# Deformable-convolution corner sums: four-step ScalarE and VectorE interpolation replaced by one VectorE multiply and one reduce, weights kept in PSUM, signals thinned

A Trainium2 kernel in raw Bass, reviewed for correctness before it was run.

## The reference

~~~python
import numpy as np
import jax
import jax.numpy as jnp
def _softmax(x, axis=-1):
    return jax.nn.softmax(x, axis=axis)
def _gelu(x):
    return jax.nn.gelu(x, approximate=True)
def _silu(x):
    return jax.nn.silu(x)
def _sigmoid(x):
    return jax.nn.sigmoid(x)
def _layernorm(x, axis=-1, eps=1e-05):
    m = jnp.mean(x, axis=axis, keepdims=True)
    v = jnp.var(x, axis=axis, keepdims=True)
    return (x - m) / jnp.sqrt(v + eps)
def _scatter_add(tgt, idx, src, axis=0):
    return tgt.at[idx].add(src)
def _segment_sum(src, seg, n):
    return jax.ops.segment_sum(src, seg, n)
kernel_name = 'mk_conv_preact_d2_conv_nchw256_r2_2fc7af'
def setup_inputs(seed: int=0):
    np.random.seed(seed)
    _w = jnp.asarray
    def _rec_inputs():
        import jax
        import jax.numpy as jnp
        _gk = jax.random.key(seed)
        x = 1.648e-05 + 1 * jax.random.normal(jax.random.fold_in(_gk, 1), (4, 128, 48, 48), jnp.float32)
        return x
    x = _rec_inputs()
    def _L0_conv_setup():
        import jax, jax.numpy as jnp
        import numpy as np
        from jax import lax
        B, CHI, CHO, H, W = (4, 128, 128, 48, 48)
        K = 9
        BN_EPS = 1e-05
        def _bilinear_gather(img, py, px):
            Hin, Win = (img.shape[1], img.shape[2])
            y0 = jnp.floor(py)
            x0 = jnp.floor(px)
            ly = py - y0
            lx = px - x0
            y0i = y0.astype(jnp.int32)
            x0i = x0.astype(jnp.int32)
            def corner(yi, xi, wgt):
                valid = (yi >= 0) & (yi < Hin) & (xi >= 0) & (xi < Win)
                yc = jnp.clip(yi, 0, Hin - 1)
                xc = jnp.clip(xi, 0, Win - 1)
                v = img[:, yc, xc]
                return v * (wgt * valid.astype(wgt.dtype))[None]
            return corner(y0i, x0i, (1 - ly) * (1 - lx)) + corner(y0i, x0i + 1, (1 - ly) * lx) + corner(y0i + 1, x0i, ly * (1 - lx)) + corner(y0i + 1, x0i + 1, ly * lx)
        def _forward(x, w_offset, b_offset, w_conv, b_conv, gamma, beta):
            om = lax.conv_general_dilated(x, w_offset, window_strides=(1, 1), padding=((1, 1), (1, 1)), dimension_numbers=('NCHW', 'OIHW', 'NCHW'))
            om = om + b_offset[None, :, None, None]
            dy = om[:, 0:2 * K:2]
            dx = om[:, 1:2 * K:2]
            mask = jax.nn.sigmoid(om[:, 2 * K:])
            ky, kx = jnp.meshgrid(jnp.arange(3), jnp.arange(3), indexing='ij')
            ky = ky.reshape(K).astype(x.dtype)
            kx = kx.reshape(K).astype(x.dtype)
            hh = jnp.arange(x.shape[2], dtype=x.dtype)
            ww = jnp.arange(x.shape[3], dtype=x.dtype)
            py = dy + (hh[None, :, None] + ky[:, None, None] - 1.0)[None]
            px = dx + (ww[None, None, :] + kx[:, None, None] - 1.0)[None]
            cols = jax.vmap(_bilinear_gather)(x, py, px)
            cols = cols * mask[:, None]
            wk = w_conv.reshape(w_conv.shape[0], w_conv.shape[1], K)
            out = jnp.einsum('bckhw,ock->bohw', cols, wk) + b_conv[None, :, None, None]
            mu = out.mean(axis=(0, 2, 3))
            var = out.var(axis=(0, 2, 3))
            xh = (out - mu[None, :, None, None]) * lax.rsqrt(var + BN_EPS)[None, :, None, None]
            y = gamma[None, :, None, None] * xh + beta[None, :, None, None]
            return jax.nn.relu(y)
        key = jax.random.key(seed)
        k1, k2, k3 = jax.random.split(key, 3)
        x = jax.random.normal(k1, (B, CHI, H, W), dtype=jnp.float32)
        w_offset = jax.random.normal(k2, (3 * K, CHI, 3, 3), dtype=jnp.float32) * 0.01
        b_offset = jnp.zeros((3 * K,), dtype=jnp.float32)
        fan_in = CHI * K
        w_conv = jax.random.normal(k3, (CHO, CHI, 3, 3), dtype=jnp.float32) / np.sqrt(fan_in)
        b_conv = jnp.zeros((CHO,), dtype=jnp.float32)
        gamma = jnp.ones((CHO,), dtype=jnp.float32)
        beta = jnp.zeros((CHO,), dtype=jnp.float32)
        return {'x': x, 'w_offset': w_offset, 'b_offset': b_offset, 'w_conv': w_conv, 'b_conv': b_conv, 'gamma': gamma, 'beta': beta}
    _L0_conv_all = _L0_conv_setup()
    _L0_conv_in = {k: v for k, v in _L0_conv_all.items() if k in ('w_offset', 'b_offset', 'w_conv', 'b_conv', 'gamma', 'beta')}
    del _L0_conv_all
    def _L1_conv_setup():
        import jax, jax.numpy as jnp
        import numpy as np
        STRIDE = (1, 1)
        PADDING = ((1, 1), (1, 1))
        DILATION = (1, 1)
        GROUPS = 1
        key = jax.random.key(seed)
        k1, k2, k3 = jax.random.split(key, 3)
        N, C_in, H, W = (32, 128, 32, 32)
        C_out, kH, kW = (128, 3, 3)
        x = jax.random.normal(k1, (N, C_in, H, W), dtype=jnp.float32)
        fan_in = C_in * kH * kW
        weight = jax.random.normal(k2, (C_out, C_in, kH, kW), dtype=jnp.float32) / np.sqrt(fan_in)
        bias = jax.random.normal(k3, (C_out,), dtype=jnp.float32) * 0.01
        return {'x': x, 'weight': weight, 'bias': bias}
    _L1_conv_all = _L1_conv_setup()
    _L1_conv_in = {k: v for k, v in _L1_conv_all.items() if k in ('weight', 'bias')}
    del _L1_conv_all
    return {'x': x, 'L0_conv_w_offset': _L0_conv_in['w_offset'], 'L0_conv_b_offset': _L0_conv_in['b_offset'], 'L0_conv_w_conv': _L0_conv_in['w_conv'], 'L0_conv_b_conv': _L0_conv_in['b_conv'], 'L0_conv_gamma': _L0_conv_in['gamma'], 'L0_conv_beta': _L0_conv_in['beta'], 'L1_conv_weight': _L1_conv_in['weight'], 'L1_conv_bias': _L1_conv_in['bias']}
def reference(x, L0_conv_w_offset, L0_conv_b_offset, L0_conv_w_conv, L0_conv_b_conv, L0_conv_gamma, L0_conv_beta, L1_conv_weight, L1_conv_bias):
    import jax
    import jax.numpy as jnp
    def _L0_conv_ref(x, w_offset, b_offset, w_conv, b_conv, gamma, beta):
        import jax, jax.numpy as jnp
        import numpy as np
        from jax import lax
        B, CHI, CHO, H, W = (4, 128, 128, 48, 48)
        K = 9
        BN_EPS = 1e-05
        def _bilinear_gather(img, py, px):
            Hin, Win = (img.shape[1], img.shape[2])
            y0 = jnp.floor(py)
            x0 = jnp.floor(px)
            ly = py - y0
            lx = px - x0
            y0i = y0.astype(jnp.int32)
            x0i = x0.astype(jnp.int32)
            def corner(yi, xi, wgt):
                valid = (yi >= 0) & (yi < Hin) & (xi >= 0) & (xi < Win)
                yc = jnp.clip(yi, 0, Hin - 1)
                xc = jnp.clip(xi, 0, Win - 1)
                v = img[:, yc, xc]
                return v * (wgt * valid.astype(wgt.dtype))[None]
            return corner(y0i, x0i, (1 - ly) * (1 - lx)) + corner(y0i, x0i + 1, (1 - ly) * lx) + corner(y0i + 1, x0i, ly * (1 - lx)) + corner(y0i + 1, x0i + 1, ly * lx)
        def _forward(x, w_offset, b_offset, w_conv, b_conv, gamma, beta):
            om = lax.conv_general_dilated(x, w_offset, window_strides=(1, 1), padding=((1, 1), (1, 1)), dimension_numbers=('NCHW', 'OIHW', 'NCHW'))
            om = om + b_offset[None, :, None, None]
            dy = om[:, 0:2 * K:2]
            dx = om[:, 1:2 * K:2]
            mask = jax.nn.sigmoid(om[:, 2 * K:])
            ky, kx = jnp.meshgrid(jnp.arange(3), jnp.arange(3), indexing='ij')
            ky = ky.reshape(K).astype(x.dtype)
            kx = kx.reshape(K).astype(x.dtype)
            hh = jnp.arange(x.shape[2], dtype=x.dtype)
            ww = jnp.arange(x.shape[3], dtype=x.dtype)
            py = dy + (hh[None, :, None] + ky[:, None, None] - 1.0)[None]
            px = dx + (ww[None, None, :] + kx[:, None, None] - 1.0)[None]
            cols = jax.vmap(_bilinear_gather)(x, py, px)
            cols = cols * mask[:, None]
            wk = w_conv.reshape(w_conv.shape[0], w_conv.shape[1], K)
            out = jnp.einsum('bckhw,ock->bohw', cols, wk) + b_conv[None, :, None, None]
            mu = out.mean(axis=(0, 2, 3))
            var = out.var(axis=(0, 2, 3))
            xh = (out - mu[None, :, None, None]) * lax.rsqrt(var + BN_EPS)[None, :, None, None]
            y = gamma[None, :, None, None] * xh + beta[None, :, None, None]
            return jax.nn.relu(y)
        return _forward(x, w_offset, b_offset, w_conv, b_conv, gamma, beta)
    def _L1_conv_ref(x, weight, bias):
        import jax, jax.numpy as jnp
        import numpy as np
        STRIDE = (1, 1)
        PADDING = ((1, 1), (1, 1))
        DILATION = (1, 1)
        GROUPS = 1
        y = jax.lax.conv_general_dilated(x, weight, window_strides=STRIDE, padding=PADDING, rhs_dilation=DILATION, dimension_numbers=('NCHW', 'OIHW', 'NCHW'), feature_group_count=GROUPS)
        return y + bias[None, :, None, None]
    def _gn(v, G=32, eps=1e-05):
        B_, C_, H_, W_ = v.shape
        g = v.reshape(B_, G, C_ // G, H_, W_)
        m = jnp.mean(g, axis=(2, 3, 4), keepdims=True)
        s = jnp.var(g, axis=(2, 3, 4), keepdims=True)
        return ((g - m) / jnp.sqrt(s + eps)).reshape(v.shape)
    def _ln_c(v, eps=1e-06):
        m = jnp.mean(v, axis=1, keepdims=True)
        s = jnp.var(v, axis=1, keepdims=True)
        return (v - m) / jnp.sqrt(s + eps)
    def _ln_t(v, eps=1e-05):
        m = jnp.mean(v, axis=-1, keepdims=True)
        s = jnp.var(v, axis=-1, keepdims=True)
        return (v - m) / jnp.sqrt(s + eps)
    def _to_tokens(v):
        B_, C_, H_, W_ = v.shape
        return v.reshape(B_, C_, H_ * W_).transpose(0, 2, 1)
    def _from_tokens(t, like):
        B_, C_, H_, W_ = like.shape
        return t.transpose(0, 2, 1).reshape(B_, C_, H_, W_)
    x = x + _L0_conv_ref(_gn(x), L0_conv_w_offset, L0_conv_b_offset, L0_conv_w_conv, L0_conv_b_conv, L0_conv_gamma, L0_conv_beta)
    x = x + _L1_conv_ref(_gn(x), L1_conv_weight, L1_conv_bias)
    return x
_drawn_inputs = setup_inputs
def setup_inputs(seed=0):
    import zlib
    import numpy as np
    out = dict(_drawn_inputs(seed))
    spreads = {'L0_conv_b_offset': (0.0, 0.1),
     'L0_conv_b_conv': (0.0, 0.8),
     'L0_conv_gamma': (1.0, 0.2),
     'L0_conv_beta': (0.0, 0.1)}
    factors = {'L1_conv_bias': 8.0}
    for name, (base, spread) in spreads.items():
        noise = np.random.default_rng([zlib.crc32(name.encode()), seed]).standard_normal(out[name].shape)
        drawn = base * np.exp(spread * noise) if base else spread * noise
        out[name] = jnp.asarray(drawn.astype(out[name].dtype))
    for name, factor in factors.items():
        out[name] = (out[name] * factor).astype(out[name].dtype)
    return out
~~~

## The kernel before

This version passed the check below.

Parts that the change does not touch are left out, as marked.

~~~python
import concourse.bass as bass
from concourse import mybir
from contextlib import ExitStack
F32 = mybir.dt.float32
I32 = mybir.dt.int32
ALU = mybir.AluOpType
ACT = mybir.ActivationFunctionType
P = 128
B, H, W = 4, 48, 48
HW = H * W
TAPS = 9
PW = W + 2
TILES = 3
CP = TILES * P
ROWS = CP // W
CHUNKS = HW // CP
ALL = B * CHUNKS
GROUP = 4
EPS = 1e-5
SIDE = H + 1
TABLE = SIDE * SIDE
ROUND = 12582912.0
NEWTON = 3
RSTEPS = 4 + 2 * NEWTON
LERPS = 3 * TILES
STEPS = 6
BY_TILE = (0, ALL - 1)
TAP_SETS = ((0, 1, 2), (3, 4, 5), (6, 7, 8))
LAST_SETS = ((0, 1, 2), (3, 4, 5), (6, 7), (8,))
TILE_ROWS = 3
LERP = 3
LEAD = 4
SUMS, TURNS = 5, 3
IMAGES = 2
def copy_lag(c):
    return 1 if c in BY_TILE else 3
def conv_lag(c):
    return 1 if c in BY_TILE else 2
SPREAD = {3: (0,), 4: (1,), 5: (2,), 6: (3,), 7: (4, 5), 8: (6, 7)}
FIRST_SPREAD = {5: (0, 1), 6: (2, 3), 7: (4, 5), 8: (6, 7)}
LAST_TAPS = (8,)
def offset_taps(c, i):
    if c == 0 and i < 3:
        return 1, tuple(range(3 * i, 3 * i + 3))
    if i == 0 and c + 1 < ALL:
        return c + 1, LAST_TAPS
    spread = SPREAD if c else FIRST_SPREAD
    if c + 2 < ALL and i in spread:
        return c + 2, spread[i]
    return None, ()
def turn_place(n):
    return (0, 3) if n == 1 else (n - 1, 1)
def index_place(n):
    return (0, 4) if n == 1 else (n - 1, 2)
def items(c):
    if c not in BY_TILE:
        return [[(k, t) for t in range(TILES)] for k in range(TAPS)]
    return [[(k, t) for k in taps] for t in range(TILES) for taps in (LAST_SETS if (c, t) == (ALL - 1, TILES - 1) else TAP_SETS)]
def first_item(c):
    return sum(len(items(i)) for i in range(c))
def all_items():
    return [(c, i) for c in range(ALL) for i in range(len(items(c)))]
def last_use(c, unit):
    return next(i for i, units in enumerate(items(c)) if unit in units)
def part_count(c):
    return c + 2
def pos_step(part):
    return part * STEPS + 1
def landed(c, i):
    return 16 * sum(len(items(e)[i]) for e in range(c + 1) if i < len(items(e)))
BANDS = 4
BR = H // BANDS
BP = BR * W
HB = BP // 2
HALF = W // 2
INV_EXTRA = (1, 3)
XN_PARTS = 3
X0 = (0, 1, 2, 4, CHUNKS)
BAND_ORDER = (1, 0, 3, 2)
MIX = 4
def build(nc, x_d, tab_d, woff_d, wconv_d, w1_d, boff_d, par_d, grid_d, out_d):
    with ExitStack() as ctx:
        def sb(name, shape, dt=F32):
            return ctx.enter_context(nc.sbuf_tensor(name, shape, dt))
        def ps(name):
            return ctx.enter_context(nc.psum_tensor(name, [P, 512], F32))
        def sem(name):
            return ctx.enter_context(nc.semaphore(name))
# ... lines 89 to 92 left out
        mixed = g[:].rearrange("p k t q c -> p (k t q c)")[:, 0:MIX * PW * HALF].rearrange("p (m r w) -> p m r w", m=MIX, w=HALF)
        acc = sb("acc", [P, SUMS, TILES, P])
        cols = sb("cols", [P, TURNS, CP])
        woff = sb("woff", [P, TAPS, 27])
        wconv = sb("wconv", [P, TAPS, P])
# ... lines 98 to 103 left out
        params = sb("params", [P, 4])
        grid = sb("grid", [P, CHUNKS, TILES, 18])
        ident = sb("ident", [P, P])
        gavg = sb("gavg", [P, P])
# ... lines 108 to 110 left out
        low = sb("low", [P, TILES, 18])
        less_frac = sb("less_frac", [P, TILES, 18])
        rest = sb("rest", [P, TILES, 18])
        edge = sb("edge", [P, TILES, 18])
        inside = sb("inside", [P, TILES, 18])
        vm = sb("vm", [P, TILES, 9])
        vsum = sb("vsum", [P, TILES, 9])
        vt = sb("vt", [9, CP])
        ut = sb("ut", [9, 2, P])
        my = sb("my", [P, 2, TILES, 9])
        row = sb("row", [P, TILES, 9])
        idx = sb("idx", [P, 2, TILES, 9], I32)
        wt = sb("wt", [P, 2, 4, TILES, 9])
        bst = sb("bst", [P, 2 * BANDS, 6])
        mv = sb("mv", [P, 2])
        dev = sb("dev", [P, 2])
        gscale = sb("gscale", [P, 2 * B])
        gshift = sb("gshift", [P, 2 * B, 17])
        ost = sb("ost", [P, ALL, 6])
        last_stats = sb("last_stats", [P, 15])
        omv = sb("omv", [P, 2])
        wz = sb("wz", [P, TILES, 9])
        rq = sb("rq", [P, 4])
        eps = sb("eps", [P, 1])
        std = sb("std", [P, 2 * B + 1])
        bna = sb("bna", [P, 4])
        OMT = ps("OMT")
        VU = ps("VU")
        TP = (ps("TP0"), ps("TP1"))
        CO = (ps("CO0"), ps("CO1"))
        PA = (ps("PA0"), ps("PA1"))
        OM, OT = OMT[0:27, 0:CP], OMT[:, CP:CP + 96]
        VT, UT = VU[0:9, 0:CP], VU[0:9, CP:CP + P]
        MX = ((OMT, VU, *TP), (*CO, *PA))
        x0_in = [sem(f"x0{i}_in") for i in range(4)]
        xr_in = [sem(f"x{b}_in") for b in range(1, B)]
        wo_in = sem("wo_in")
        gr_in = sem("gr_in")
        wc_in = sem("wc_in")
        w1_in = sem("w1_in")
        consts = sem("consts")
        stats_in = sem("stats_in")
        dev_ready = sem("dev_ready")
        group_sums = sem("group_sums")
# ... lines 155 to 158 left out
        u_summed = sem("u_summed")
        u_copied = sem("u_copied")
        om_ready = sem("om_ready")
        om_copied = sem("om_copied")
        om_turned = sem("om_turned")
        mask_ready = sem("mask_ready")
        idx_ready = sem("idx_ready")
        wt_ready = sem("wt_ready")
        v_ready = sem("v_ready")
        v_turned = sem("v_turned")
        v_copied = sem("v_copied")
        gathered = [sem(f"gathered{i}") for i in range(max(len(items(c)) for c in range(ALL)))]
        scaled = sem("scaled")
        lerped = sem("lerped")
        turned = sem("turned")
        copied = sem("copied")
        conved = sem("conved")
        out_copied = sem("out_copied")
        index_step = sem("index_step")
        rsqrt_step = sem("rsqrt_step")
        bn_terms = sem("bn_terms")
        warm = sem("warm")
        std_ready = sem("std_ready")
        inv_ready = sem("inv_ready")
        bn_ready = sem("bn_ready")
        w_mixed = sem("w_mixed")
# ... lines 185 to 195 left out
        def interior(t, row, rows):
            return t[:, row:row + rows, 1:1 + W]
        def group_stats(n):
            return (VU if n < B else OMT)[:, 500:502]
        def scale_of(n):
            return gscale[:, n:n + 1]
# ... lines 202 to 236 left out
        def _(pl):
            xn4 = xn[:].rearrange("p (b r) w -> p b r w", b=IMAGES)
            pl.memset(wz[:], 0.0).then_inc(consts, 1)
            pl.memset(eps[:], EPS).then_inc(consts, 1)
            pl.memset(last_stats[:, 0:1], float(B * HW - 2 * P)).then_inc(consts, 1)
            pl.memset(gshift[:], 0.0).then_inc(consts, 1)
            pl.memset(gavg[:], 1.0 / GROUP).then_inc(consts, 1)
            pl.memset(ident[:], 0.0).then_inc(consts, 1)
            gv = gavg[:].rearrange("p (a b) -> p a b", b=GROUP)
            pl.wait_ge(consts, 5)
            pl.affine_select(out=gv, in_=gv, compare_op=ALU.is_ge, fill=0.0, base=0,
                             pattern=[[-GROUP, P // GROUP], [0, GROUP]], channel_multiplier=1).then_inc(consts, 1)
            pl.wait_ge(consts, 7)
            pl.affine_select(out=gv, in_=gv, compare_op=ALU.is_ge, fill=0.0, base=GROUP - 1,
                             pattern=[[GROUP, P // GROUP], [0, GROUP]], channel_multiplier=-1).then_inc(consts, 1)
            pl.affine_select(out=ident[:], in_=ident[:], compare_op=ALU.not_equal, fill=1.0, base=0,
                             pattern=[[-1, P]], channel_multiplier=1).then_inc(consts, 1)
            pl.memset(xn4[:, :, 0:PW:PW - 1, :], 0.0).then_inc(consts, 1)
            pl.memset(xn4[:, :, 1:1 + H, 0:PW:PW - 1], 0.0).then_inc(consts, 1)
            for c in range(ALL):
                pl.wait_ge(idx_ready, 1 if c == 0 else part_count(c))
                for i, units in enumerate(items(c)):
                    if c == 0 and i == len(TAP_SETS):
                        pl.wait_ge(idx_ready, 2)
                    if c:
                        used = max(last_use(c - 1, unit) for unit in units)
                        if i < len(items(c - 1)):
                            used = max(used, i)
                        pl.wait_ge(lerped, (first_item(c - 1) + used + 1) * LERP)
                    if first_item(c) + i >= LEAD:
                        pl.wait_ge(turned, first_item(c) + i - LEAD + 1)
                    for k, t in units:
                        pl.indirect_dma_start(
                            out=g[:, k, t].rearrange("p q c -> p (q c)"), out_offset=None, in_=tab_d,
                            in_offset=bass.IndirectOffsetOnAxis(ap=idx[:, c % 2, t, k:k + 1], axis=0),
                        ).then_inc(gathered[i], 16)
            def add(b):
                for j in range(0, BANDS, 2):
                    pl.wait_ge(relued, b * BANDS + (BAND_ORDER.index(j) + 1))
                    add_band(pl, b, j).then_inc(added, 1)
            def mix_band(b, h):
                pl.wait_ge(normed, b * BANDS + (h + 1))
                if b:
                    pl.wait_ge(conv1, MIX * ((b - 1) * BANDS + min(h + 2, BANDS)))
                for m in range(MIX):
                    mix(pl, b, h, m).then_inc(mixed_ready, 1)
            add(0)
            for b in range(B - 1):
                mix_band(b, 1)
                mix_band(b, 2)
                add(b + 1)
                mix_band(b, 3)
                mix_band(b + 1, 0)
# ... lines 290 to 292 left out
        def _(pe):
# ... lines 294 to 307 left out
            def offset_conv(c, taps=range(TAPS), first=0, rows=ROWS):
# ... lines 309 to 313 left out
                if taps[-1] == TAPS - 1:
                    last.then_inc(om_ready, 1)
            def turn_offsets(part, tiles=range(TILES)):
                pe.wait_ge(om_copied, part + 1)
                for t in tiles:
# ... lines 319 to 325 left out
            def conv_shift(c, t, lo, hi):
                if c == ALL - 1:
                    pe.wait_ge(out_copied, c + t - 1)
                elif c > 1:
                    pe.wait_ge(out_copied, c - 1)
                pe.wait_ge(u_copied, c // CHUNKS + 1)
                pe.wait_ge(v_copied, c + 1)
                nc.tensor.matmul(co_bank(c, t)[:, lo:hi], ut[:, c // CHUNKS % 2, :], vt[:, lo:hi], start=True, stop=False)
            def conv_item(c, i):
                units = items(c)[i]
                s = first_item(c) + i
                runs = [(k, t, P) for k, t in units] if c in BY_TILE else [(units[0][0], 0, CP)]
                if i == 0:
                    pe.wait_ge(wcs_ready, c // CHUNKS + 1)
                for n, (k, t, size) in enumerate(runs):
                    if k == 0:
                        conv_shift(c, t, t * P, t * P + size)
                    if n == 0:
                        pe.wait_ge(copied, s + 1)
                    last = nc.tensor.matmul(co_bank(c, t)[:, t * P:t * P + size], wcs[:, c // CHUNKS % 2, k, :], cols[:, s % TURNS, n * P:n * P + size],
                                            start=False, stop=(k == TAPS - 1))
                last.then_inc(conved, 1)
            def turn_item(c, i):
                units = items(c)[i]
                s = first_item(c) + i
                pe.wait_ge(lerped, (s + 1) * LERP)
                if s > 1:
                    pe.wait_ge(copied, s - 1)
                for n in range(len(units)):
                    last = nc.tensor.transpose(TP[s % 2][:, n * P:(n + 1) * P], acc[:, s % SUMS, n, :], ident[:])
                last.then_inc(turned, 1)
            pe.wait_ge(consts, 8)
            warm_up(14)
            group_mean(0)
            warm_up(2)
            group_var(0)
            warm_up(7)
            pe.wait_ge(wo_in, 32)
# ... lines 364 to 377 left out
            for c in range(ALL):
                b, j = c // CHUNKS + 1, c % CHUNKS
                ahead = c + 1 < ALL
                prep = b < B
                for k in range(len(items(c))):
                    n, taps = offset_taps(c, k)
                    if taps and taps[0] == 0:
                        pe.wait_ge(wt_ready, part_count(n - 1))
                        pe.wait_ge(xn_ready, 2 * (n // CHUNKS) + XN_PARTS)
                    if taps:
                        offset_conv(n, taps)
# ... lines 389 to 409 left out
            warm_up(10)
            def layer1_band(n, h, stats=None):
                if n > 1:
                    pe.wait_ge(finished, 2 * (n - 1))
                for m in range(MIX):
                    if n == 0:
                        pe.wait_ge(mixed0, m + 1)
                    else:
                        pe.wait_ge(mixed_ready, MIX * (n - 1) + m + 1)
                    for ky in range(3):
# ... lines 420 to 422 left out
                    last.then_inc(conv1, 1)
                    if stats is not None and m == 0:
                        group_mean(stats)
                    if stats is not None and m == 2:
                        group_var(stats)
            pe.wait_ge(w_mixed, 4)
            group_mean(B)
            group_var(B)
            for b in range(B):
                for h in range(BANDS):
                    layer1_band(b * BANDS + h, h, b + B + 1 if h == 2 and b + 1 < B else None)
        @block.scalar
        def _(act):
            def norm_xn(b, part):
                first, last = (((0, TILE_ROWS + 1), (TILE_ROWS + 1, ROWS + 1), (ROWS + 1, H)) if b == 0 else ((0, ROWS + 1), (ROWS + 1, H)))[part]
                act.wait_ge(gn_ready, b + 1)
                nc.scalar.activation(interior(xn, b % IMAGES * PW + 1 + first, last - first), rows_of(x, b * HW + first * W, (last - first) * W),
                                     ACT.Identity, scale=scale_of(b), bias=shift_of(b)).then_inc(xn_ready, 1)
            def scale_weights(b):
                act.wait_ge(gn_ready, b + 1)
                act.wait_ge(wc_in, 32)
                if b > 1:
                    act.wait_ge(conved, first_item((b - 1) * CHUNKS))
                nc.scalar.activation(wcs[:, b % 2].rearrange("p k c -> p (k c)"), wconv[:].rearrange("p k c -> p (k c)"),
                                     ACT.Copy, scale=scale_of(b)).then_inc(wcs_ready, 1)
            def copy_u(b):
                act.wait_ge(u_summed, b + 1)
                nc.scalar.activation(ut[:, b % 2, :], UT, ACT.Copy).then_inc(u_copied, 1)
            def copy_offsets(part, lo=0, hi=CP):
                act.wait_ge(om_ready, part + 1)
                nc.scalar.activation(om[:, lo:hi], OM[:, lo:hi], ACT.Identity, bias=boff[:]).then_inc(om_copied, 1)
            def masks(part, lo=0, hi=TILES):
                act.wait_ge(om_turned, part + 1)
                act.wait_ge(index_step, pos_step(part))
                nc.scalar.activation(mask[:, lo:hi], OT.rearrange("p (t n) -> p t n", n=32)[:, lo:hi, 18:27], ACT.Sigmoid).then_inc(mask_ready, 1)
            def deviation_of(n):
                act.wait_ge(group_sums, 2 * n + 2)
                nc.scalar.activation(std[:, n:n + 1], group_stats(n)[:, 1:2], ACT.Sqrt, bias=eps[:]).then_inc(std_ready, 1)
            def copy_v(c):
                act.wait_ge(v_turned, c + 1)
                if c:
                    act.wait_ge(conved, first_item(c - 1) + (1 if c - 1 not in BY_TILE else (TILES - 1) * len(TAP_SETS) + 1))
                nc.scalar.activation(vt[:], VT, ACT.Copy).then_inc(v_copied, 1)
            def copy_cols(c, i):
                size = len(items(c)[i]) * P
                s = first_item(c) + i
                act.wait_ge(turned, s + 1)
                if s >= TURNS:
                    act.wait_ge(conved, s - TURNS + 1)
                nc.scalar.activation(cols[:, s % TURNS, 0:size], TP[s % 2][:, 0:size], ACT.Copy).then_inc(copied, 1)
            def copy_out_tile(t):
                lo, hi = t * P, (t + 1) * P
                act.wait_ge(conved, first_item(ALL) if t == TILES - 1 else first_item(ALL - 1) + (t + 1) * len(TAP_SETS))
                nc.scalar.activation(o[:, (ALL - 1) * CP + lo:(ALL - 1) * CP + hi], co_bank(ALL - 1, t)[:, lo:hi],
                                     ACT.Identity, bias=params[:, 0:1]).then_inc(out_copied, 1)
            def copy_out(c):
                act.wait_ge(conved, first_item(c + 1))
                nc.scalar.activation(o[:, c * CP:(c + 1) * CP], CO[c % 2][:, 0:CP], ACT.Identity, bias=params[:, 0:1]).then_inc(out_copied, 1)
            def scale_item(c, i):
                s = first_item(c) + i
                act.wait_ge(gathered[i], landed(c, i))
                if s > 1:
                    act.wait_ge(lerped, (s - 1) * LERP)
                for n, (k, t) in enumerate(items(c)[i]):
                    last = nc.scalar.activation(PA[s % 2][:, n * P:(n + 1) * P], g[:, k, t, 0, :], ACT.Copy, scale=wt[:, c % 2, 0, t, k:k + 1])
                last.then_inc(scaled, 1)
            for i in (1, 3):
                act.dma_start(x[:, X0[i] * CP:X0[i + 1] * CP], x_d[:, 0, X0[i] * CP:X0[i + 1] * CP]).then_inc(x0_in[i], 16)
            act.wait_ge(consts, 2)
            nc.scalar.activation(mask[:, 0, 0:1], wz[:, 0, 0:1], ACT.Sqrt, bias=eps[:])
            deviation_of(0)
            act.wait_ge(consts, 11)
            norm_xn(0, 0)
            nc.scalar.activation(mask[:, 2], wz[:, 2], ACT.Sigmoid).then_inc(warm, 1)
            norm_xn(0, 1)
            act.wait_ge(wo_in, 32)
            copy_offsets(0, 0, TILE_ROWS * W)
            masks(0, 0, 1)
            norm_xn(0, 2)
            copy_offsets(1, TILE_ROWS * W, CP)
            masks(1, 1, TILES)
            copy_u(0)
            act.wait_ge(wt_ready, 1)
            scale_item(0, 0)
            scale_weights(0)
            copy_v(0)
            order = all_items()
            copies = 0
            for c in range(ALL):
                b, j = c // CHUNKS + 1, c % CHUNKS
                ahead = c + 1 < ALL
                prep = b < B
                act.wait_ge(wt_ready, part_count(c))
                for k in range(1 if c == 0 else 0, len(items(c))):
                    scale_item(c, k)
                    while copies <= first_item(c) + k - copy_lag(c):
                        copy_cols(*order[copies])
                        copies += 1
                    if c and k == (1 if c in BY_TILE else 5):
                        copy_out(c - 1)
                    if c == ALL - 1 and k == 3:
                        nc.scalar.activation(rq[:, 0:1], eps[:], ACT.Sqrt, bias=eps[:]).then_inc(warm, 1)
                    if c == ALL - 1 and k in (4, 7):
                        copy_out_tile(k // len(TAP_SETS) - 1)
                    if ahead and turn_place(c + 1) == (c, k):
                        copy_offsets(part_count(c + 1) - 1)
                    if ahead and index_place(c + 1) == (c, k):
                        masks(part_count(c + 1) - 1)
                    if ahead and k == 7:
                        copy_v(c + 1)
# ... lines 533 to 543 left out
            def relu(b):
                for j in BAND_ORDER:
                    ob = o[:, b * HW + j * BP:b * HW + (j + 1) * BP]
                    nc.scalar.activation(ob, ob, ACT.Relu, scale=bna[:, 0:1], bias=bna[:, 1:2]).then_inc(relued, 1)
            def normalise(b):
                act.wait_ge(gn_ready, b + B + 1)
                for h in range(BANDS):
                    first, last = (h * BR + 1 if h else 0), min((h + 1) * BR + 1, H)
                    if b >= IMAGES:
                        if b > IMAGES or h:
                            act.wait_ge(mixed_ready, MIX * ((b - IMAGES) * BANDS + h))
                        else:
                            act.wait_ge(mixed0, MIX)
                    nc.scalar.activation(interior(xn, b % IMAGES * PW + first + 1, last - first), rows_of(x, b * HW + first * W, (last - first) * W),
                                         ACT.Identity, scale=scale_of(b + B), bias=shift_of(b + B)).then_inc(normed, 1)
            act.wait_ge(bn_terms, ALL + 6)
            nc.scalar.activation(std[:, 2 * B:], omv[:, 1:2], ACT.Sqrt, bias=eps[:]).then_inc(std_ready, 1)
            act.wait_ge(bn_ready, 2)
            for b in range(B):
                relu(b)
# ... lines 564 to 566 left out
        def _(dve):
            def rsqrt(n, out, var):
# ... lines 569 to 573 left out
                v, y, t, nv = (rq[:, i:i + 1] for i in range(4))
                nc.vector.tensor_scalar(nv, var, EPS, -0.5, ALU.add, ALU.mult).then_inc(rsqrt_step, 1)
                done[0] += 1
                step(nc.vector.tensor_scalar(v, var, EPS, None, ALU.add))
# ... lines 578 to 586 left out
            def deviation(n):
# ... lines 588 to 590 left out
                dve.wait_ge(dev_ready, n + 1)
                nc.vector.scalar_tensor_tensor(dev[:, 1:2], dev[:, 0:1], dev[:, 0:1], mv[:, 1:2], ALU.mult, ALU.add).then_inc(group_terms, 1)
            stds = [0]
            def inverse_std(n, out):
# ... lines 595 to 598 left out
            def group_scale_std(n):
                inverse_std(n, scale_of(n))
                nc.vector.scalar_tensor_tensor(shift_of(n), group_stats(n)[:, 0:1], -1.0, scale_of(n), ALU.mult, ALU.mult).then_inc(gn_ready, 1)
            def group_scale(n, nr):
                dve.wait_ge(group_sums, 2 * n + 2)
                rsqrt(nr, scale_of(n), group_stats(n)[:, 1:2])
                nc.vector.scalar_tensor_tensor(shift_of(n), group_stats(n)[:, 0:1], -1.0, scale_of(n), ALU.mult, ALU.mult).then_inc(gn_ready, 1)
            def statistics(b):
                for j in range(CHUNKS):
                    if b == 0 and j in X0:
                        dve.wait_ge(x0_in[X0.index(j)], 16)
                    nc.vector.bn_stats(bst[:, j, :], x[:, b * HW + j * CP:b * HW + (j + 1) * CP]).then_inc(stats_in, 1)
                stats_done[0] += CHUNKS
                aggregate(CHUNKS)
            def indices(c, part, lo=0, hi=TILES):
# ... lines 614 to 620 left out
                nc.vector.scalar_tensor_tensor(low[:, n], ot[:, n, 0:18], -0.5, grid[:, j, n], ALU.add, ALU.add)
                nc.vector.scalar_tensor_tensor(pos[:, n], grid[:, j, n], -ROUND, ot[:, n, 0:18], ALU.add, ALU.add).then_inc(index_step, 1)
                dve.wait_ge(index_step, s + 1)
                nc.vector.tensor_scalar(low[:, n], low[:, n], ROUND - 1.0, ROUND + H - 1.0, ALU.max, ALU.min)
                nc.vector.tensor_scalar(pos[:, n], pos[:, n], -1.0, float(H), ALU.max, ALU.min).then_inc(index_step, 1)
                dve.wait_ge(index_step, s + 2)
                nc.vector.tensor_scalar(row[:, n], low[:, n, 0:9], -ROUND, float(SIDE), ALU.add, ALU.mult).then_inc(index_step, 1)
                if whole:
                    nc.vector.tensor_scalar(edge[:], pos[:], -1.0, float(H), ALU.mult, ALU.add)
                dve.wait_ge(index_step, s + 3)
                nc.vector.scalar_tensor_tensor(idx[:, c % 2, n], low[:, n, 9:18], float(b * TABLE + SIDE + 1) - ROUND, row[:, n], ALU.add, ALU.add).then_inc(idx_ready, 1)
                nc.vector.scalar_tensor_tensor(less_frac[:, n], low[:, n], -ROUND, pos[:, n], ALU.add, ALU.subtract).then_inc(index_step, 1)
                dve.wait_ge(index_step, s + 4)
                last = nc.vector.tensor_scalar(rest[:, n], less_frac[:, n], 1.0, None, ALU.add)
# ... lines 635 to 638 left out
                dve.wait_ge(index_step, s + 5)
                nc.vector.tensor_tensor(my[:, 0, n], mask[:, n], rest[:, n, 0:9], ALU.mult)
                last = nc.vector.scalar_tensor_tensor(my[:, 1, n], mask[:, n], -1.0, my_y, ALU.mult, ALU.mult)
                if whole:
                    last = nc.vector.scalar_tensor_tensor(vm[:], inside[:, :, 0:9], 1.0, mask[:], ALU.min, ALU.mult)
                last.then_inc(index_step, 1)
                dve.wait_ge(index_step, s + 6)
                for q in range(4):
                    if q % 2:
                        last = nc.vector.scalar_tensor_tensor(wt[:, c % 2, q, n], my[:, q // 2, n], -1.0, my_x, ALU.mult, ALU.mult)
                    else:
                        last = nc.vector.tensor_tensor(wt[:, c % 2, q, n], my[:, q // 2, n], rest[:, n, 9:18], ALU.mult)
                last.then_inc(wt_ready, 1)
                if whole:
                    if c:
                        dve.wait_ge(v_turned, c)
                    nc.vector.scalar_tensor_tensor(vsum[:], inside[:, :, 9:18], 1.0, vm[:], ALU.min, ALU.mult).then_inc(v_ready, 1)
            def tile_statistics(t):
                dve.wait_ge(out_copied, ALL + t)
                out = last_stats[:, 3 + 6 * (t - 1):9 + 6 * (t - 1)] if t else ost[:, ALL - 1, :]
                lo = (ALL - 1) * CP + t * P
                nc.vector.bn_stats(out, o[:, lo:lo + P]).then_inc(bn_terms, 1)
            def out_statistics(c):
                dve.wait_ge(out_copied, c + 1)
                nc.vector.bn_stats(ost[:, c, :], o[:, c * CP:(c + 1) * CP]).then_inc(bn_terms, 1)
            def lerp_item(c, i):
                units = items(c)[i]
                s = first_item(c) + i
                dve.wait_ge(gathered[i], landed(c, i))
                dve.wait_ge(scaled, s + 1)
                for q in range(1, 4):
                    if q > 1:
                        dve.wait_ge(lerped, s * LERP + q - 1)
                    if q == 3 and s >= SUMS:
                        dve.wait_ge(turned, s - SUMS + 1)
                    for n, (k, t) in enumerate(units):
                        a = PA[s % 2][:, n * P:(n + 1) * P]
                        last = nc.vector.scalar_tensor_tensor(acc[:, s % SUMS, n, :] if q == 3 else a, g[:, k, t, q, :],
                                                              wt[:, c % 2, q, t, k:k + 1], a, ALU.mult, ALU.add)
                    last.then_inc(lerped, 1)
            statistics(0)
            deviation(0)
            y, t, nv = (rq[:, i:i + 1] for i in range(1, 4))
            dve.wait_ge(group_sums, 2)
            dve.wait_ge(std_ready, 1)
            nc.vector.tensor_scalar(nv, group_stats(0)[:, 1:2], EPS, -0.5, ALU.add, ALU.mult).then_inc(inv_ready, 1)
            inverse_std(0, y)
            nc.vector.tensor_scalar(t, y, y, nv, ALU.mult, ALU.mult).then_inc(inv_ready, 1)
            dve.wait_ge(inv_ready, 3)
            nc.vector.scalar_tensor_tensor(scale_of(0), t, 1.5, y, ALU.add, ALU.mult).then_inc(inv_ready, 1)
            dve.wait_ge(inv_ready, 4)
            nc.vector.scalar_tensor_tensor(shift_of(0), group_stats(0)[:, 0:1], -1.0, scale_of(0), ALU.mult, ALU.mult).then_inc(gn_ready, 1)
            dve.wait_ge(gr_in, 16)
            dve.wait_ge(warm, 1)
            indices(0, 0, 0, 1)
            indices(0, 1, 1, TILES)
            for c in range(ALL):
                b, j = c // CHUNKS + 1, c % CHUNKS
                prep = b < B
                for k in range(len(items(c))):
                    lerp_item(c, k)
                    if c and k == (2 if c in BY_TILE else 7):
                        out_statistics(c - 1)
                    if c == ALL - 1 and k == 4:
                        tile_statistics(0)
                    if c == ALL - 1 and k == 5:
                        dve.wait_ge(bn_terms, ALL)
                        nc.vector.bn_aggr(omv[:], ost[:].rearrange("p a b -> p (a b)")).then_inc(bn_terms, 1)
                    if c == ALL - 1 and k == 6:
                        dve.wait_ge(bn_terms, ALL + 1)
                        nc.vector.tensor_scalar(last_stats[:, 1:2], omv[:, 0:1], 1.0, None, ALU.mult).then_inc(bn_terms, 1)
                        nc.vector.tensor_scalar(last_stats[:, 2:3], omv[:, 1:2], float(B * HW - 2 * P), None, ALU.mult).then_inc(bn_terms, 1)
                    if c == ALL - 1 and k == 7:
                        tile_statistics(1)
                    if c + 1 < ALL and index_place(c + 1) == (c, k):
                        indices(c + 1, part_count(c + 1) - 1)
                    if prep and (j, k) == (1, 5):
                        dve.wait_ge(xr_in[b - 1], 16)
# ... lines 717 to 721 left out
                    if c == ALL - 2 and k == 6:
                        dve.wait_ge(w1_in, 16)
                        nc.vector.tensor_scalar(w_outer, w1_rows[:, :, 0], 0.5, None, ALU.mult).then_inc(w_mixed, 1)
                        dve.wait_ge(w_mixed, 1)
                        nc.vector.scalar_tensor_tensor(w_outer, w1_rows[:, :, 2], 0.5, w_outer, ALU.mult, ALU.add).then_inc(w_mixed, 1)
                        dve.wait_ge(w_mixed, 2)
                        nc.vector.scalar_tensor_tensor(w_plus, w1_rows[:, :, 1], 0.5, w_outer, ALU.mult, ALU.add).then_inc(w_mixed, 1)
                        nc.vector.scalar_tensor_tensor(w_minus, w1_rows[:, :, 1], -0.5, w_outer, ALU.mult, ALU.add).then_inc(w_mixed, 1)
            tile_statistics(TILES - 1)
            dve.wait_ge(bn_terms, ALL + 4 + 1)
            dve.wait_ge(wc_in, 32)
            nc.vector.bn_aggr(omv[:], last_stats[:]).then_inc(bn_terms, 1)
            inverse_std(2 * B, bna[:, 2:3])
            nc.vector.scalar_tensor_tensor(bna[:, 3:4], bna[:, 2:3], -1.0, params[:, 1:2], ALU.mult, ALU.mult).then_inc(bn_terms, 1)
            nc.vector.tensor_tensor(bna[:, 0:1], bna[:, 2:3], params[:, 1:2], ALU.mult).then_inc(bn_ready, 1)
            dve.wait_ge(bn_terms, ALL + 7)
            nc.vector.scalar_tensor_tensor(bna[:, 1:2], omv[:, 0:1], bna[:, 3:4], params[:, 2:3], ALU.mult, ALU.add).then_inc(bn_ready, 1)
            def sums(b):
                def pieces(j):
# ... lines 741 to 743 left out
                for j in range(1, BANDS, 2):
                    dve.wait_ge(relued, b * BANDS + (BAND_ORDER.index(j) + 1))
                    add_band(nc.vector, b, j).then_inc(summed, 1)
                    dve.wait_ge(summed, b * (BANDS // 2) + (j // 2 + 1))
# ... lines 748 to 753 left out
            def finish(n, h):
# ... lines 755 to 758 left out
                dve.wait_ge(conv1, MIX * n + 2)
                nc.vector.scalar_tensor_tensor(even, m1, params[:, 3:4], even, ALU.add, ALU.add).then_inc(unmixed, 1)
                nc.vector.scalar_tensor_tensor(odd, m1, params[:, 3:4], odd, ALU.add, ALU.add).then_inc(unmixed, 1)
                dve.wait_ge(unmixed, s + 1)
                nc.vector.tensor_tensor(even, even, m0, ALU.add).then_inc(unmixed, 1)
                dve.wait_ge(conv1, MIX * n + 3)
                dve.wait_ge(unmixed, s + 2)
                nc.vector.tensor_tensor(odd, odd, m2, ALU.subtract).then_inc(unmixed, 1)
                dve.wait_ge(unmixed, s + 3)
                nc.vector.tensor_tensor(even, even, m2, ALU.add).then_inc(finished, 1)
                dve.wait_ge(conv1, MIX * n + 4)
                dve.wait_ge(unmixed, s + 4)
# ... lines 771 to 787 left out
def kernel(x, L0_conv_w_offset, L0_conv_b_offset, L0_conv_w_conv, L0_conv_b_conv, L0_conv_gamma, L0_conv_beta,
# ... lines 789 to 814 left out
    aps = [nc.dram_tensor(name, a.shape, F32, kind="ExternalInput").ap() for name, a in arrays.items()]
    out = nc.dram_tensor("out_dram", (P, B * HW), F32, kind="ExternalOutput").ap()
# ... lines 817 to 821 left out
~~~

## The change

The bilinear sum of four gathered corners moves entirely to VectorE. One broadcast `tensor_tensor` scales all corners of an item in place in `g`, and one `tensor_reduce` adds them into `acc`. The corner weights move to the free PSUM bank `PA[1]`, so the multiply has only one SBUF input, and ScalarE keeps only its copies. Waits already implied by other chains are dropped, and `conved` is raised only at the items in `conv_signals`.

~~~diff
--- before.py
+++ after.py
@@ -4,8 +4,9 @@
 F32 = mybir.dt.float32
 I32 = mybir.dt.int32
 ALU = mybir.AluOpType
 ACT = mybir.ActivationFunctionType
+AX = mybir.AxisListType
 P = 128
 B, H, W = 4, 48, 48
 HW = H * W
 TAPS = 9
@@ -21,15 +22,13 @@
 TABLE = SIDE * SIDE
 ROUND = 12582912.0
 NEWTON = 3
 RSTEPS = 4 + 2 * NEWTON
-LERPS = 3 * TILES
 STEPS = 6
 BY_TILE = (0, ALL - 1)
 TAP_SETS = ((0, 1, 2), (3, 4, 5), (6, 7, 8))
 LAST_SETS = ((0, 1, 2), (3, 4, 5), (6, 7), (8,))
 TILE_ROWS = 3
-LERP = 3
 LEAD = 4
 SUMS, TURNS = 5, 3
 IMAGES = 2
 def copy_lag(c):
@@ -67,8 +66,16 @@
 def pos_step(part):
     return part * STEPS + 1
 def landed(c, i):
     return 16 * sum(len(items(e)[i]) for e in range(c + 1) if i < len(items(e)))
+def conv_signals(c):
+    shift = (TILES - 1) * len(TAP_SETS) if c in BY_TILE else 0
+    tiles = [(t + 1) * len(TAP_SETS) - 1 for t in range(TILES - 1)] if c == ALL - 1 else []
+    return sorted({shift, len(items(c)) - 1, *tiles})
+def convs_to(c, i=None):
+    i = len(items(c)) - 1 if i is None else i
+    assert i in conv_signals(c)
+    return sum(len(conv_signals(e)) for e in range(c)) + conv_signals(c).index(i) + 1
 BANDS = 4
 BR = H // BANDS
 BP = BR * W
 HB = BP // 2
@@ -119,9 +126,8 @@
         ut = sb("ut", [9, 2, P])
         my = sb("my", [P, 2, TILES, 9])
         row = sb("row", [P, TILES, 9])
         idx = sb("idx", [P, 2, TILES, 9], I32)
-        wt = sb("wt", [P, 2, 4, TILES, 9])
         bst = sb("bst", [P, 2 * BANDS, 6])
         mv = sb("mv", [P, 2])
         dev = sb("dev", [P, 2])
         gscale = sb("gscale", [P, 2 * B])
@@ -138,8 +144,9 @@
         VU = ps("VU")
         TP = (ps("TP0"), ps("TP1"))
         CO = (ps("CO0"), ps("CO1"))
         PA = (ps("PA0"), ps("PA1"))
+        wt = PA[1][:, 0:2 * 4 * TILES * 9].rearrange("p (n q t k) -> p n q t k", n=2, q=4, k=9)
         OM, OT = OMT[0:27, 0:CP], OMT[:, CP:CP + 96]
         VT, UT = VU[0:9, 0:CP], VU[0:9, CP:CP + P]
         MX = ((OMT, VU, *TP), (*CO, *PA))
         x0_in = [sem(f"x0{i}_in") for i in range(4)]
@@ -167,10 +174,9 @@
         v_ready = sem("v_ready")
         v_turned = sem("v_turned")
         v_copied = sem("v_copied")
         gathered = [sem(f"gathered{i}") for i in range(max(len(items(c)) for c in range(ALL)))]
-        scaled = sem("scaled")
-        lerped = sem("lerped")
+        sum_step = sem("sum_step")
         turned = sem("turned")
         copied = sem("copied")
         conved = sem("conved")
         out_copied = sem("out_copied")
@@ -261,9 +267,10 @@
                     if c:
                         used = max(last_use(c - 1, unit) for unit in units)
                         if i < len(items(c - 1)):
                             used = max(used, i)
-                        pl.wait_ge(lerped, (first_item(c - 1) + used + 1) * LERP)
+                        if first_item(c - 1) + used > first_item(c) + i - LEAD:
+                            pl.wait_ge(sum_step, (first_item(c - 1) + used + 1) * 2)
                     if first_item(c) + i >= LEAD:
                         pl.wait_ge(turned, first_item(c) + i - LEAD + 1)
                     for k, t in units:
                         pl.indirect_dma_start(
@@ -343,13 +350,14 @@
                     if n == 0:
                         pe.wait_ge(copied, s + 1)
                     last = nc.tensor.matmul(co_bank(c, t)[:, t * P:t * P + size], wcs[:, c // CHUNKS % 2, k, :], cols[:, s % TURNS, n * P:n * P + size],
                                             start=False, stop=(k == TAPS - 1))
-                last.then_inc(conved, 1)
+                if i in conv_signals(c):
+                    last.then_inc(conved, 1)
             def turn_item(c, i):
                 units = items(c)[i]
                 s = first_item(c) + i
-                pe.wait_ge(lerped, (s + 1) * LERP)
+                pe.wait_ge(sum_step, (s + 1) * 2)
                 if s > 1:
                     pe.wait_ge(copied, s - 1)
                 for n in range(len(units)):
                     last = nc.tensor.transpose(TP[s % 2][:, n * P:(n + 1) * P], acc[:, s % SUMS, n, :], ident[:])
@@ -441,9 +449,9 @@
             def scale_weights(b):
                 act.wait_ge(gn_ready, b + 1)
                 act.wait_ge(wc_in, 32)
                 if b > 1:
-                    act.wait_ge(conved, first_item((b - 1) * CHUNKS))
+                    act.wait_ge(conved, convs_to((b - 1) * CHUNKS - 1))
                 nc.scalar.activation(wcs[:, b % 2].rearrange("p k c -> p (k c)"), wconv[:].rearrange("p k c -> p (k c)"),
                                      ACT.Copy, scale=scale_of(b)).then_inc(wcs_ready, 1)
             def copy_u(b):
                 act.wait_ge(u_summed, b + 1)
@@ -460,33 +468,23 @@
                 nc.scalar.activation(std[:, n:n + 1], group_stats(n)[:, 1:2], ACT.Sqrt, bias=eps[:]).then_inc(std_ready, 1)
             def copy_v(c):
                 act.wait_ge(v_turned, c + 1)
                 if c:
-                    act.wait_ge(conved, first_item(c - 1) + (1 if c - 1 not in BY_TILE else (TILES - 1) * len(TAP_SETS) + 1))
+                    act.wait_ge(conved, convs_to(c - 1, (TILES - 1) * len(TAP_SETS) if c - 1 in BY_TILE else 0))
                 nc.scalar.activation(vt[:], VT, ACT.Copy).then_inc(v_copied, 1)
             def copy_cols(c, i):
                 size = len(items(c)[i]) * P
                 s = first_item(c) + i
                 act.wait_ge(turned, s + 1)
-                if s >= TURNS:
-                    act.wait_ge(conved, s - TURNS + 1)
                 nc.scalar.activation(cols[:, s % TURNS, 0:size], TP[s % 2][:, 0:size], ACT.Copy).then_inc(copied, 1)
             def copy_out_tile(t):
                 lo, hi = t * P, (t + 1) * P
-                act.wait_ge(conved, first_item(ALL) if t == TILES - 1 else first_item(ALL - 1) + (t + 1) * len(TAP_SETS))
+                act.wait_ge(conved, convs_to(ALL - 1, None if t == TILES - 1 else (t + 1) * len(TAP_SETS) - 1))
                 nc.scalar.activation(o[:, (ALL - 1) * CP + lo:(ALL - 1) * CP + hi], co_bank(ALL - 1, t)[:, lo:hi],
                                      ACT.Identity, bias=params[:, 0:1]).then_inc(out_copied, 1)
             def copy_out(c):
-                act.wait_ge(conved, first_item(c + 1))
+                act.wait_ge(conved, convs_to(c))
                 nc.scalar.activation(o[:, c * CP:(c + 1) * CP], CO[c % 2][:, 0:CP], ACT.Identity, bias=params[:, 0:1]).then_inc(out_copied, 1)
-            def scale_item(c, i):
-                s = first_item(c) + i
-                act.wait_ge(gathered[i], landed(c, i))
-                if s > 1:
-                    act.wait_ge(lerped, (s - 1) * LERP)
-                for n, (k, t) in enumerate(items(c)[i]):
-                    last = nc.scalar.activation(PA[s % 2][:, n * P:(n + 1) * P], g[:, k, t, 0, :], ACT.Copy, scale=wt[:, c % 2, 0, t, k:k + 1])
-                last.then_inc(scaled, 1)
             for i in (1, 3):
                 act.dma_start(x[:, X0[i] * CP:X0[i + 1] * CP], x_d[:, 0, X0[i] * CP:X0[i + 1] * CP]).then_inc(x0_in[i], 16)
             act.wait_ge(consts, 2)
             nc.scalar.activation(mask[:, 0, 0:1], wz[:, 0, 0:1], ACT.Sqrt, bias=eps[:])
@@ -501,21 +499,17 @@
             norm_xn(0, 2)
             copy_offsets(1, TILE_ROWS * W, CP)
             masks(1, 1, TILES)
             copy_u(0)
-            act.wait_ge(wt_ready, 1)
-            scale_item(0, 0)
             scale_weights(0)
             copy_v(0)
             order = all_items()
             copies = 0
             for c in range(ALL):
                 b, j = c // CHUNKS + 1, c % CHUNKS
                 ahead = c + 1 < ALL
                 prep = b < B
-                act.wait_ge(wt_ready, part_count(c))
                 for k in range(1 if c == 0 else 0, len(items(c))):
-                    scale_item(c, k)
                     while copies <= first_item(c) + k - copy_lag(c):
                         copy_cols(*order[copies])
                         copies += 1
                     if c and k == (1 if c in BY_TILE else 5):
@@ -660,23 +654,22 @@
                 nc.vector.bn_stats(out, o[:, lo:lo + P]).then_inc(bn_terms, 1)
             def out_statistics(c):
                 dve.wait_ge(out_copied, c + 1)
                 nc.vector.bn_stats(ost[:, c, :], o[:, c * CP:(c + 1) * CP]).then_inc(bn_terms, 1)
-            def lerp_item(c, i):
+            def sum_item(c, i):
                 units = items(c)[i]
                 s = first_item(c) + i
+                (k, t), size = units[0], len(units)
+                if size > 1 and units[1][0] == k:
+                    corners, weights = g[:, k, t:t + size], wt[:, c % 2, :, t:t + size, k].rearrange("p q u -> p u q")
+                else:
+                    corners, weights = g[:, k:k + size, t], wt[:, c % 2, :, t, k:k + size].rearrange("p q u -> p u q")
+                if i == 0:
+                    dve.wait_ge(wt_ready, part_count(c))
                 dve.wait_ge(gathered[i], landed(c, i))
-                dve.wait_ge(scaled, s + 1)
-                for q in range(1, 4):
-                    if q > 1:
-                        dve.wait_ge(lerped, s * LERP + q - 1)
-                    if q == 3 and s >= SUMS:
-                        dve.wait_ge(turned, s - SUMS + 1)
-                    for n, (k, t) in enumerate(units):
-                        a = PA[s % 2][:, n * P:(n + 1) * P]
-                        last = nc.vector.scalar_tensor_tensor(acc[:, s % SUMS, n, :] if q == 3 else a, g[:, k, t, q, :],
-                                                              wt[:, c % 2, q, t, k:k + 1], a, ALU.mult, ALU.add)
-                    last.then_inc(lerped, 1)
+                nc.vector.tensor_tensor(corners, corners, weights.unsqueeze(3).to_broadcast([P, size, 4, P]), ALU.mult).then_inc(sum_step, 1)
+                dve.wait_ge(sum_step, 2 * s + 1)
+                nc.vector.tensor_reduce(acc[:, s % SUMS, 0:size, :], corners.rearrange("p u q c -> p u c q"), AX.X, ALU.add).then_inc(sum_step, 1)
             statistics(0)
             deviation(0)
             y, t, nv = (rq[:, i:i + 1] for i in range(1, 4))
             dve.wait_ge(group_sums, 2)
@@ -695,9 +688,9 @@
             for c in range(ALL):
                 b, j = c // CHUNKS + 1, c % CHUNKS
                 prep = b < B
                 for k in range(len(items(c))):
-                    lerp_item(c, k)
+                    sum_item(c, k)
                     if c and k == (2 if c in BY_TILE else 7):
                         out_statistics(c - 1)
                     if c == ALL - 1 and k == 4:
                         tile_statistics(0)
~~~

## The check

The check is the build for the chip, then a run in the instruction-level simulator with its race detector on. The run must end, and the outputs must be finite and agree with the reference within bounds. The ways it can end:

A. it passes
B. a data race: two accesses to the same memory (SBUF, PSUM or DRAM) that nothing orders, a PSUM bank conflict among them
C. a semaphore race: a wait that different increments can meet, or an increment or clear that is not ordered with a wait and can change what the wait sees
D. deadlock or hang: instructions wait on each other for ever, whether the build finds the cycle, the simulator stops, or the run times out
E. NaN or inf turns up in an output or on the way
F. wrong values: finite, but they differ from the reference by more than the check allows
G. a read of memory that was never written or still holds another tile's data, or an access out of bounds
H. the build refuses the kernel: no space, an operand or instruction that the hardware rules do not allow, or a check of the builder such as low-precision accumulation
I. the chip stops the program with an error

## The review, before the run

**`g` reuse.** The gather DMA writes `g`, the multiply rewrites it in place, and the reduce reads it after `dve.wait_ge(sum_step, 2 * s + 1)`. Pool waits on `sum_step` only if `first_item(c - 1) + used > first_item(c) + i - LEAD`. Otherwise it relies on `turned`, whose transpose waited for `(s + 1) * 2`.
- Chunk 1, i=0: `used` is 6 and 6 > 5, so it waits for 14, which is item 6 reduced.
- Chunk 1, i=1: 6 is not above 6, and `turned >= 7` means item 6 was turned.
- Chunk 23, i=1: F-4 against F-3, covered by `turned`. At i=2, F-1 > F-2, so it waits explicitly.

The same chain orders reuse of each `gathered[i]`.

**`acc`, 5 slots, explicit wait removed.** The reduce of s overwrites what the transpose of s-5 read. The gather of s was issued after `turned >= s - 3`, so item s-4 was turned. VectorE waits for that gather, so the order holds.

**`cols`, 3 slots, `conved` wait removed.** The copy of s waits for `turned >= s + 1`. With `conv_lag` 1 or 2, conv s-3 should be issued no later than step s-1, ahead of transpose s on the same engine. The Trainium skill's TensorE page says matmuls start and end in program order. The kernel already relies on this by signalling only the last matmul of a group.

**`conved` counts.** The signal sets are {6, 8} for chunk 0, {0, 8} for middle chunks and {2, 5, 6, 9} for chunk 23, which has ten items.
- `copy_v` asks for 6 or 0, the item holding the last `conv_shift`.
- `copy_out_tile` asks for 2, 5 and 9.
- `copy_out` and `scale_weights` ask for the last item of a chunk.

All of these are members, so the assertion holds and each wait means what it meant before.

**`wt` in PSUM.** It takes 2·4·3·9 = 216 fp32 values, under 512. VectorE alone writes and reads it. The read follows `wt_ready >= part_count(c)`; chunk 0 needs 2 and both parts are issued earlier. Slot `(c+1)%2` is rewritten at (c,2), after later `sum_step` waits have covered chunk c-1. Layer 1 writes this bank as `MX[1][3]`, after the last transpose has waited for the last sum.

**Shapes and hardware rules.** The multiply has three free dimensions, [size, 4, 128], in both branches, including size 1. It has one PSUM input, as the Trainium skill's PSUM page requires of VectorE, and it writes exactly over its own input. The reduce goes from [size, 128, 4] to [size, 128] over the innermost axis. The `q` order of weights and corners is unchanged. All data is fp32, so only the rounding order moves.

**Deadlock.** Waits were removed or kept at the same point. The one new wait, `wt_ready` on VectorE, is for work already issued. Transpose s needs copy s-2, which ScalarE reaches without needing transpose s. ScalarE's `masks` at (c,2) needs sum (c,2), which needs transpose s-4 and so copy s-6, already done.

**Least trust.** `scaled` also ordered ScalarE before VectorE and PE. The `VU` bank is shared by `copy_v`, `copy_u`, PE transposes and VectorE reads of `group_stats`.
- In middle chunks, from the second item of chunk 1 on, transpose s still waits for copy s-2, made in ScalarE's step s+1, so PE loses nothing.
- In chunk 0, transposes 0 and 1 no longer follow `copy_u(0)` through `scaled`. If the first turn of `vsum` comes before `turn_item(0, 0)`, it never had that cover and must hold its own wait. Its place is in lines left out.
- VectorE now trails ScalarE's steps more loosely. Its `VU` reads follow `group_sums` from PE.
- `warm_up`'s output bank is also hidden. `PA[1]` would matter only if it runs between the first offset turn and the end of the loop.
- The positional order of the `tensor_reduce` arguments cannot be confirmed from the code shown.

Chances: A 73, B 11, C 1, D 3, E 1, F 3, G 1, H 6, I 1.

Forecast: A

## The result

The version passed the check. It also gave the right result on a Trainium2 chip.

## Why

The version passed the simulator with its race detector on and gave the right result on a chip. The multiply in place, the PSUM operand, the broadcast and the positional `AX.X, ALU.add` are therefore all accepted and right. Every slip named below was not run.

**Multiply, then reduce, on one engine.** The multiply of item s brings `sum_step` to 2s+1. The reduce waits with `dve.wait_ge(sum_step, 2 * s + 1)` and brings it to 2s+2. Only VectorE raises this semaphore, so each value has one meaning. With `2 * s` in that wait, no semaphore would hold the reduce back from corners still being scaled.

**`acc`, whose own wait was removed.** Slot `s % SUMS` was last read by the transpose of item s-5. Pool issues the gather of s only after `pl.wait_ge(turned, first_item(c) + i - LEAD + 1)`, which is s-3 transposed items, 0 to s-4. VectorE waits for that gather in `gathered[i]` before it touches the slot. The margin is one item: with `LEAD` at 6, only items up to s-6 would be covered.

**`g`, whose wait became conditional.** A gather may overwrite corners only after the last item that used them was reduced. A transposed item was reduced, because `turn_item` waits for `(s + 1) * 2`.
- In chunks 2 to 22 the previous user is item s-9, well inside s-4, so no direct wait is needed.
- Chunk 1 starts at item 9. Its first gather reuses corners of item 6, while `turned` shows only items 0 to 5. The condition is 6 > 5, so Pool waits for 14.
- Chunk 23 starts at item 207. At i=2 the last user is item 206, and 206 > 205 keeps the wait, for 414.

Dropping the wait everywhere would have raced in both of these transitions.

**`conved`, renumbered.** Chunk 0 and each middle chunk signal twice, so 46 signals precede chunk 23, which adds four. `copy_out_tile` then waits for 47, 48 and 50. `convs_to` asserts that the item asked for is one that signals, and the signals come from PE in item order. Had `copy_out` kept `first_item(c + 1)`, ScalarE in chunk 1 at item 5 would wait for 9. The ninth signal belongs to item 0 of chunk 4, whose input ScalarE copies only later in its own code. That is a deadlock.

**`wt` in PSUM.** It needs 216 fp32 values of a bank of 512. Within the first layer VectorE alone touches it in the lines printed. Each multiply has one PSUM input and one SBUF input. The weights of the next chunk go into the slot of chunk c-1. They are written after sums of chunk c, whose `sum_step` waits show that the multiplies of chunk c-1 are finished.

**`cols`, whose `conved` wait was removed.** The copy of s still waits for `turned >= s + 1`. It is safe if PE issues the convolution of s-3 before the transpose of s. That part of the PE loop is left out above. The clean race detector shows that the accesses are ordered, but the line that does it cannot be quoted.

**Not settled.** The bank of `warm_up` and the first turn of `vsum` are in lines left out; the pass shows only that no conflict was found there. No timing is printed, so whether the change is faster is open.

## On a chip

A simulator pass leaves open whether real engine timing exposes stale data; the Trainium skill's VectorE page reports that on silicon a VectorE instruction can read stale what the one before it wrote when no semaphore stands between them. Here the code has that wait between multiply and reduce, and the chip run gave the right result. Nothing shown covers other timings or inputs.

## The review in hindsight

The forecast was right. What decided it was following the removed waits to other chains: "The gather of s was issued after `turned >= s - 3`, so item s-4 was turned" settles `acc`. The numbers at the edges of the by-tile chunks, 6 > 5 and F-1 > F-2, settle `g`. The `conved` sets were written out in full and checked against each waiter printed.

For `cols` the step "conv s-3 should be issued no later than step s-1" rested on left-out lines and said so with "should"; the run bears out the order it needs. The doubts about `VU`, `warm_up` and the reduce's argument order were reasonable and came to nothing.

One small imprecision: "Slot `(c+1)%2` is rewritten at (c,2)" skips chunk 1, whose `index_place` is (0, 4). That slot then has no earlier weights, so nothing changes.

## What to carry to other kernels

When a change removes a wait as implied, name the chain that replaces it and count it at the transitions between loop shapes, not only in the steady state; here the direct wait was still needed at the first gather of chunk 1 and at one gather of chunk 23. When a semaphore is raised less often, recompute every waiter's number and check that the event it needs still signals. When in-place work is split over two instructions of one engine, keep a semaphore wait or an explicit drain between them.
